# A change to a kernel

A Trainium2 kernel in raw Bass. Each change is traced through the code before it is run; then its result is given, and at the end why.

## The inputs

From the reference program:

~~~python
kernel_name = 'mk_gnn_preln_d1_gnn_r64_0878eb'
_drawn_inputs = setup_inputs
def setup_inputs(seed: int=0):
    np.random.seed(seed)
    _w = jnp.asarray
    def _rec_inputs():
        import jax
        import jax.numpy as jnp
        _gk = jax.random.key(seed)
        x = -0.000202 + 1 * jax.random.normal(jax.random.fold_in(_gk, 1), (100000, 64), jnp.float32)
        src = jax.random.randint(jax.random.fold_in(_gk, 2), (25000,), 0, 100000, jnp.int32)
        dst = jax.random.randint(jax.random.fold_in(_gk, 3), (25000,), 0, 100000, jnp.int32)
        _o = jnp.argsort(dst, stable=True)
        src = src[_o]
        dst = dst[_o]
        edge_attr_32 = 0.000189758 + 1.00013 * jax.random.normal(jax.random.fold_in(_gk, 11), (25000, 32), jnp.float32)
        return (x, src, dst, edge_attr_32)
    x, src, dst, edge_attr_32 = _rec_inputs()
    def _L0_gnn_setup():
        import jax, jax.numpy as jnp
        import numpy as np
        N_NODES = 100000
        N_EDGES = 25000
        NODE_F = 64
        EDGE_F = 32
        BN_EPS = 1e-05
        key = jax.random.key(seed)
        ks = jax.random.split(key, 8)
        in_dim = 2 * NODE_F + EDGE_F
        scale = 1.0 / np.sqrt(in_dim)
        return {'node_attrs': jax.random.normal(ks[0], (N_NODES, NODE_F), jnp.float32), 'edge_index': jax.random.randint(ks[1], (2, N_EDGES), 0, N_NODES, jnp.int64), 'edge_attrs': jax.random.normal(ks[2], (N_EDGES, EDGE_F), jnp.float32), 'W_f': jax.random.normal(ks[3], (in_dim, NODE_F), jnp.float32) * scale, 'b_f': jnp.zeros((NODE_F,), jnp.float32), 'W_s': jax.random.normal(ks[4], (in_dim, NODE_F), jnp.float32) * scale, 'b_s': jnp.zeros((NODE_F,), jnp.float32), 'gamma': jnp.ones((NODE_F,), jnp.float32), 'beta': jnp.zeros((NODE_F,), jnp.float32)}
    _L0_gnn_all = _L0_gnn_setup()
    _L0_gnn_in = {k: v for k, v in _L0_gnn_all.items() if k in ('W_f', 'b_f', 'W_s', 'b_s', 'gamma', 'beta')}
    del _L0_gnn_all
    return {'x': x, 'src': src, 'dst': dst, 'edge_attr_32': edge_attr_32, 'L0_gnn_W_f': _L0_gnn_in['W_f'], 'L0_gnn_b_f': _L0_gnn_in['b_f'], 'L0_gnn_W_s': _L0_gnn_in['W_s'], 'L0_gnn_b_s': _L0_gnn_in['b_s'], 'L0_gnn_gamma': _L0_gnn_in['gamma'], 'L0_gnn_beta': _L0_gnn_in['beta']}
def setup_inputs(seed=0):
    import zlib
    import numpy as np
    out = dict(_drawn_inputs(seed))
    spreads = {'L0_gnn_b_f': (0.0, 0.8),
     'L0_gnn_b_s': (0.0, 0.8),
     'L0_gnn_gamma': (1.0, 0.2),
     'L0_gnn_beta': (0.0, 0.1)}
    factors = {}
    for name, (base, spread) in spreads.items():
        noise = np.random.default_rng([zlib.crc32(name.encode()), seed]).standard_normal(out[name].shape)
        drawn = base * np.exp(spread * noise) if base else spread * noise
        out[name] = jnp.asarray(drawn.astype(out[name].dtype))
    for name, factor in factors.items():
        out[name] = (out[name] * factor).astype(out[name].dtype)
    return out
~~~

## The kernel

This version passes the check below. Parts that the changes do not touch are left out, as marked.

~~~python
import math
from contextlib import ExitStack
import concourse.bass as bass
from concourse import mybir
F32 = mybir.dt.float32
BF16 = mybir.dt.bfloat16
I32 = mybir.dt.int32
ALU = mybir.AluOpType
ACT = mybir.ActivationFunctionType
AX = mybir.AxisListType
P = 128
NODES, EDGES, F, EF = 100000, 25000, 64, 32
EPS = 1e-5
TILES = 4
# ... lines 15 to 20 left out
GROUPS = ALL_TILES // TILES
LAST = GROUPS - 1
# ... lines 23 to 25 left out
UNROLL = 6
ITERS = LAST // UNROLL
# ... lines 28 to 35 left out
LATE = 2
EARLY = GROUPS - LATE
LATE_TILES = LATE * TILES
# ... lines 39 to 45 left out
DUMP = (2 * TILES + 1) * P
FILL = 74
assert ALL_TILES == TILES * GROUPS and ITERS * UNROLL == LAST and UNROLL % SLOTS == 0 and UNROLL % G_SLOTS == 0
assert UNROLL % S_SLOTS == 0
assert 0 < LAST_ROWS < BULK and (N_REST + DUMP) % FILL == 0 and LATE == 2
assert (SPILL + 1 + SKEW) // UNROLL >= 1 and UNROLL % COMB_SLOTS == 0 and LATE <= UNROLL
S_BLK = 32
K_BLK = 32
BLOCKS = [(r, min(S_BLK, SPILL * BULK - r)) for r in range(0, SPILL * BULK, S_BLK)]
SPILLED_BLOCKS = len(BLOCKS)
BLOCKS += [(r, min(K_BLK, N_ROWS - r)) for r in range(SPILL * BULK, N_ROWS, K_BLK)]
NB = len(BLOCKS)
M_BUFS = 8
# ... lines 59 to 73 left out
LAST_PIECES = ((0, 16, 8), (16, 8, 0), (24, 5, 5))
SPLIT = 3
class Group:
# ... lines 77 to 84 left out
    def n(self):
        return self.it * UNROLL + self.off
    def slot(self, ring):
        return self.off % ring
    def uses(self, ring):
        return self.it * (UNROLL // ring) + self.off // ring
# ... lines 91 to 95 left out
    def late(self):
        return self.known and self.n >= EARLY
# ... lines 98 to 103 left out
def wait_group(eng, sem, g, per=1):
# ... lines 105 to 108 left out
def run_groups(eng, step, extra):
    for u in range(UNROLL):
        step(Group(0, u))
    with eng.Fori(1, ITERS) as it:
        for u in range(UNROLL):
            step(Group(it, u))
    for u in range(GROUPS - LAST + extra):
        step(Group(ITERS, u))
class Shared:
    pass
class Programs:
    def __init__(self, sync, gpsimd, vector, scalar, tensor):
        self.sync, self.gpsimd, self.vector, self.scalar, self.tensor = sync, gpsimd, vector, scalar, tensor
def carver(region):
    used = [0]
    def take(*shape, dt=F32):
        n = math.prod(shape)
        size = n if dt != BF16 else (n + 1) // 2
        part = region[:, used[0]:used[0] + size]
        used[0] += size
        assert used[0] <= region.shape[1], (used, region.shape)
        if dt != F32:
            part = part.bitcast(dt)
        if len(shape) == 2:
            part = part.rearrange("p (a b) -> p a b", b=shape[1])
        if len(shape) == 3:
            part = part.rearrange("p (a b c) -> p a b c", b=shape[1], c=shape[2])
        return part
    return take
def build(nc, x, src, dst, ea, w_f, b_f, w_s, b_s, gamma, beta, out, msgs, y_spill):
    x_rows = x[0:P * N_ROWS, :].rearrange("(p r) f -> p r f", p=P)
    ea_tiles = ea[0:P * E_COLS, :].rearrange("(p t) f -> p t f", p=P)
    m_rows = msgs[0:P * N_ROWS, :].rearrange("(p r) f -> p r f", p=P)
    out_rows = out[0:P * N_ROWS, :].rearrange("(p r) f -> p r f", p=P)
    src_rows = nc.dram_tensor("src_rows_dram", (ALL_TILES * P,), F32, kind="Internal").ap()
    with ExitStack() as outer:
        def sem(name):
            return outer.enter_context(nc.semaphore(name))
        def keep(name, shape, dt=F32):
            return outer.enter_context(nc.sbuf_tensor(name, shape, dt))
        at = Shared()
        at.y_kept = keep("y_kept", [P, KEPT_ROWS, F])
        at.ones = keep("ones", [P, P])
        at.ident = keep("ident", [P, P])
        at.eps_col = keep("eps_col", [P, 1])
        at.one_col = keep("one_col", [P, 1])
        at.msg_sum = keep("msg_sum", [P, F])
        at.small = keep("small", [P, 4])
        at.target = keep("target", [P, UNROLL, TILES], I32)
        at.late_comb = keep("late_comb", [P, LATE_TILES, F])
        late = keep("late", [P, 2 * LATE_TILES, F])
        at.late_msg = late[:, 0:LATE_TILES, :]
        at.was_read = late[:, LATE_TILES:2 * LATE_TILES, :]
# ... lines 162 to 167 stand in the diff
        at.ps_all = outer.enter_context(nc.psum_tensor("ps_all", [P, 2 * Y_ROWS, F], F32))
        at.accumulated = sem("accumulated")
        at.comb_copied = sem("comb_copied")
        at.target_done = sem("target_done")
        at.y_done = sem("y_done")
        at.z_turned = sem("z_turned")
        at.spilled = sem("spilled")
        at.sum_kept = sem("sum_kept")
        at.late_read = sem("late_read")
        one = stage_one(nc, sem, keep, at, x, src, dst, ea, w_f, b_f, w_s, b_s, msgs, y_spill, src_rows,
                        x_rows, ea_tiles, m_rows)
        two = stage_two(nc, sem, keep, at, msgs, y_spill, gamma, beta, out, m_rows, out_rows)
        block = outer.enter_context(nc.Block())
        @block.sync
        def _(sp):
            one.sync(sp)
            two.sync(sp)
        @block.gpsimd
        def _(pool):
            one.gpsimd(pool)
            two.gpsimd(pool)
        @block.vector
        def _(dve):
            one.vector(dve)
            two.vector(dve)
        @block.scalar
        def _(act):
            one.scalar(act)
            two.scalar(act)
        @block.tensor
        def _(pe):
            one.tensor(pe)
            two.tensor(pe)
def stage_one(nc, sem, keep, at, x, src, dst, ea, w_f, b_f, w_s, b_s, msgs, y_spill, src_rows,
              x_rows, ea_tiles, m_rows):
    y_kept, ones, ident, eps_col, one_col, msg_sum = at.y_kept, at.ones, at.ident, at.eps_col, at.one_col, at.msg_sum
    small, target = at.small, at.target
    late_comb, late_msg, late_ids = at.late_comb, at.late_msg, at.late_ids
    was_read = at.was_read
# ... lines 207 to 219 stand in the diff
    xn = then(SLOTS, BULK, F)
    xc = then(2, ROWS, F)
    eas = then(E_SLOTS, TILES, EF)
    row_ssq = then(ROWS)
    row_lnv = then(ROWS)
    ids = then(2, ALL_TILES, dt=I32)
    xg = then(G_SLOTS, GATHERED, F)
    cross = xg[:, :, :, :].rearrange("p s g f -> p (s g f)")[:, 0:TILES * TILES * P].rearrange(
        "p (b t e) -> p b t e", b=TILES, e=P)
    src_all = then(S_SLOTS, TILES, P)
    same = then(TILES * (TILES + 1) // 2, P)
    z_t = then(TILES, P)
    ea_t = then(P)
    spl = then(TILES, 2 * F)
    soft = then(TILES, 2 * F)
    gate = then(TILES, F)
    msg = then(TILES, F)
    comb = then(COMB_SLOTS, TILES, F)
    not_later = then(TILES, P, dt=BF16)
    ids_turned = gate[:, :, :].rearrange("p (h t) f -> p h (t f)", h=2)
    upto = same[:, 0, :]
    under_sums = carver(at.sums[:, :])
    w_z = under_sums(2 * F)
    w_e = under_sums(TILES, 2 * F)
    src_f = under_sums(ALL_TILES)
    real = under_sums(P)
    own = under_sums(UNROLL, TILES)
    ones_r = under_sums(P, dt=BF16)[0:SPLIT, :]
    b_cast = under_sums(2 * F, dt=BF16)[0:SPLIT, :]
    under_late = carver(at.before_bias)
    b_row = under_late(2 * F)[0:SPLIT, :]
    b_left = under_late(SPLIT, 2 * F)[0:SPLIT, :, :]
    b_part = under_late(SPLIT, 2 * F, dt=BF16)[0:SPLIT, :, :]
    sq = at.m_last[:, 0:ROWS, :]
    def bank(i):
        return at.ps_all[:, i * BANK_ROWS:(i + 1) * BANK_ROWS, :].rearrange("p r f -> p (r f)")
    ps_z = bank(0).rearrange("p (t e) -> p t e", e=P)
    ps_v = [bank(1 + i).rearrange("p (t f) -> p t f", f=2 * F) for i in range(2)]
    bank_k = bank(3).rearrange("p (t e) -> p t e", e=P)
    ps_upto = bank_k[:, 0, :]
    ps_ids = bank_k[:, 1:3, :]
    row_sum = bank_k[:, 3, 0:ROWS]
    bank_c = bank(4)
    ps_c = bank_c[:, 0:TILES * F].rearrange("p (t f) -> p t f", f=F)
    ps_e = bank_c[:, TILES * F:TILES * F + P]
    ps_sum = bank(5)[:, 0:TILES * F].rearrange("p (t f) -> p t f", f=F)
    ps_h = at.ps_all[:, 6 * BANK_ROWS:7 * BANK_ROWS, :]
# ... lines 267 to 270 left out
    def late_tiles(g):
        return slice((g.n - EARLY) * TILES, (g.n - EARLY + 1) * TILES)
    def msg_of(g):
        return late_msg[:, late_tiles(g), :] if g.late else msg[:, :, :]
    def comb_of(g):
        return late_comb[:, late_tiles(g), :] if g.late else comb[:, g.slot(COMB_SLOTS), :, :]
    def wait_slot(eng, g):
        if g.late:
            eng.wait_ge(slots_free, min(g.n + 1, COMB_SLOTS - 1 + EARLY))
# ... lines 280 to 333 left out
    def sync(sp):
# ... lines 335 to 351 left out
        def load_nodes(g):
# ... lines 353 to 360 left out
            else:
                sp.dma_start(xn[:, slot, :, :],
                             x_rows[:, bass.ds((g.n - SKEW) * BULK, BULK), :]).then_inc(x_loaded[slot], 16)
        def load_edges(g):
# ... lines 365 to 373 left out
            else:
                sp.dma_start(eas[:, slot, :, :],
                             ea_tiles[:, bass.ds(g.n * TILES, TILES), :]).then_inc(ea_loaded[slot], 16)
        def load_sources(g):
            wait_group(sp, same_done, g.back(S_SLOTS))
            wait_group(sp, not_later_done, g.back(S_SLOTS))
            sp.dma_start(src_all[:, g.slot(S_SLOTS), :, :].rearrange("p t e -> p (t e)"),
                         src_rows[bass.ds(g.n * TILES * P, TILES * P)].rearrange("(a n) -> a n", a=1)
# ... lines 382 to 390 left out
        def zero_table(u):
# ... lines 392 to 395 left out
            if u == ZERO_PARTS - 1:
# ... lines 397 to 400 left out
                sp.dma_start(msgs[P * N_ROWS:NODES + DUMP, :].rearrange("(p r) f -> p (r f)", p=FILL),
# ... lines 402 to 406 left out
        for u in range(SLOTS, UNROLL + 1):
# ... lines 408 to 411 left out
            if u < UNROLL:
                load(Group(0, u))
        with sp.Fori(1, ITERS) as it:
            for u in range(UNROLL):
# ... lines 416 to 418 left out
    def gpsimd(pool):
# ... lines 420 to 427 left out
        def gather(n, tiles):
            if n >= G_SLOTS:
                pool.wait_ge(centred, n - G_SLOTS + 1)
            for j in tiles:
                for c in range(2):
                    pool.indirect_dma_start(
                        xg[:, n % G_SLOTS, 2 * j + c, :], None, x,
                        bass.IndirectOffsetOnAxis(ap=ids[:, c, n * TILES + j:n * TILES + j + 1], axis=0),
                    ).then_inc(gathered[n % G_SLOTS], 16)
        def accumulate(n):
# ... lines 438 to 442 left out
            for j in range(TILES):
                pool.indirect_dma_start(
                    msgs, bass.IndirectOffsetOnAxis(ap=target[:, n % UNROLL, j:j + 1], axis=0),
                    comb[:, n % COMB_SLOTS, j, :], None, compute_op=ALU.add,
# ... lines 447 to 462 left out
        for n in range(behind, EARLY):
            accumulate(n)
        pool.wait_ge(late_listed, 1)
        pool.wait_ge(accumulated, 16 * TILES * EARLY)
        for t in range(LATE_TILES):
            pool.indirect_dma_start(
                was_read[:, t, :], None, msgs, bass.IndirectOffsetOnAxis(ap=late_ids[:, t:t + 1], axis=0),
            ).then_inc(late_read, 16)
    def vector(dve):
# ... lines 472 to 480 left out
        dve.tensor_reduce(small[:, 0:1], upto[:, :], AX.X, ALU.add).then_inc(prep, 1)
        dve.wait_ge(prep, 1)
        for j in range(TILES):
            dve.tensor_scalar(dump_row[:, j:j + 1], small[:, 0:1], float(NODES + P * j - 1), None, ALU.add)
            dve.tensor_scalar(dump_late[:, j:j + 1], small[:, 0:1], float(NODES + P * (TILES + 1 + j) - 1), None, ALU.add)
        dve.tensor_scalar(small[:, 1:2], small[:, 0:1], float(E_REST) + 0.5, None, ALU.is_lt)
        dve.tensor_scalar(small[:, 2:3], small[:, 0:1], float(NODES + TILES * P - 1), None, ALU.add)
        dve.tensor_copy(src_f[:, :], ids[:, 0, :]).then_inc(prep, 1)
        dve.wait_ge(prep, 2)
        dve.tensor_scalar(real[:, :], ones[:, :], small[:, 1:2], None, ALU.mult)
        dve.tensor_tensor(small[:, 3:4], src_f[:, E_COLS:ALL_TILES], small[:, 2:3],
                          ALU.subtract).then_inc(prep, 1)
        dve.wait_ge(prep, 3)
        dve.tensor_scalar(src_f[:, E_COLS:ALL_TILES], small[:, 3:4], small[:, 1:2], small[:, 2:3],
                          ALU.mult, ALU.add).then_inc(prep, 1)
        dve.wait_ge(prep, 4)
        dve.sem_inc(ids_ready, 1)
        dve.tensor_copy(late_ids[:, :], ids[:, 0, EARLY * TILES:ALL_TILES]).then_inc(late_listed, 1)
        dve.tensor_copy(own[:, 0, :], src_f[:, 0:TILES]).then_inc(own_staged, 1)
        def stage_sources(g):
            wait_group(dve, target_done, g.back(UNROLL))
            dve.tensor_copy(own[:, g.slot(UNROLL), :],
                            src_f[:, bass.ds(g.n * TILES, TILES)]).then_inc(own_staged, 1)
        def less_mean(g, rows, x_of):
            n = rows.stop - rows.start
            return dve.scalar_tensor_tensor(
                out=xc[:, g.slot(2), rows, :], in0=row_sum[:, rows].unsqueeze(2).to_broadcast([P, n, F]),
                scalar=-1.0 / F, in1=x_of, op0=ALU.mult, op1=ALU.add)
        def centre_nodes(g):
# ... lines 510 to 513 left out
            dve.tensor_reduce(row_sum[:, rows], xn[:, slot, :, :], AX.X, ALU.add).then_inc(nodes_summed, 1)
# ... lines 515 to 519 left out
        def centre_edges(g):
# ... lines 521 to 523 left out
            dve.tensor_reduce(row_sum[:, rows], xg[:, slot, :, :], AX.X, ALU.add).then_inc(edges_summed, 1)
# ... lines 525 to 527 left out
        def sum_squares(g):
# ... lines 529 to 531 left out
            dve.tensor_reduce(row_ssq[:, rows], sq[:, rows, :], AX.X, ALU.add).then_inc(ssq_done, 1)
        def count_not_later(g, b):
# ... lines 534 to 537 left out
            ins = dve.scalar_tensor_tensor(
                out=not_later[:, b, :], in0=src_all[:, slot, b, :], scalar=own[:, g.slot(UNROLL), b:b + 1],
                in1=ps_upto, op0=ALU.is_equal, op1=ALU.mult, accum_out=no_later[:, b:b + 1])
            if b == TILES - 1:
                ins.then_inc(not_later_done, 1)
        def later_ones(g):
# ... lines 544 to 546 left out
            dve.tensor_tensor(of_g[:, :], matches[:, :], no_later[:, :], ALU.subtract).then_inc(later_done, 1)
        def cross_source(g):
# ... lines 549 to 551 left out
            for b in range(TILES):
                ins = dve.scalar_tensor_tensor(
                    out=cross[:, b, :, :], in0=src_all[:, slot, :, :], scalar=own[:, before.slot(UNROLL), b:b + 1],
                    in1=ones[:, :].unsqueeze(1).to_broadcast([P, TILES, P]), op0=ALU.is_equal, op1=ALU.mult,
                    accum_out=in_last[:, b:b + 1])
            ins.then_inc(cross_done, 1)
        def later_in_last():
            dve.wait_ge(cross_done, 1)
            dve.wait_ge(later_done, LAST)
            dve.tensor_tensor(later_late[:, :], later_late[:, :], in_last[:, :], ALU.add).then_inc(later_joined, 1)
            dve.wait_ge(later_joined, 1)
        def targets(g):
            rows = own[:, g.slot(UNROLL), :]
            of_g = later_late if g.late and g.n < LAST else later
            dump = dump_late if g.late and g.n == LAST else dump_row
            wait_group(dve, moved_done, g.back(1))
            dve.tensor_tensor(gap[:, :], dump[:, :], rows, ALU.subtract).then_inc(gap_done, 1)
# ... lines 569 to 571 left out
            dve.scalar_tensor_tensor(out=moved[:, :], in0=of_g[:, :], scalar=0.5, in1=gap[:, :],
                                     op0=ALU.is_gt, op1=ALU.mult).then_inc(moved_done, 1)
            wait_group(dve, moved_done, g)
            wait_slot(dve, g)
            dve.tensor_tensor(target[:, g.slot(UNROLL), :], moved[:, :], rows, ALU.add).then_inc(target_done, 1)
        def softplus(g):
# ... lines 578 to 580 left out
            dve.scalar_tensor_tensor(out=soft[:, :, :], in0=ps_v[g.slot(2)][:, :, :], scalar=0.0, in1=spl[:, :, :],
                                     op0=ALU.max, op1=ALU.add).then_inc(soft_done, 1)
        def normalise(g):
# ... lines 584 to 588 left out
            dve.scalar_tensor_tensor(out=h, in0=h, scalar=0.0,
                                     in1=row_rstd[:, 0:GATHERED].unsqueeze(2).to_broadcast([P, GATHERED, F]),
                                     op0=ALU.max, op1=ALU.mult).then_inc(h_done, 1)
        def normalise_nodes(g, half):
# ... lines 593 to 598 left out
            dve.scalar_tensor_tensor(out=ps_h[:, :, :], in0=xc[:, g.slot(2), rows, :], scalar=0.0,
                                     in1=row_rstd[:, rows].unsqueeze(2).to_broadcast([P, n, F]),
                                     op0=ALU.max, op1=ALU.mult).then_inc(half_scaled, 1)
        def residual(g, spill, part):
# ... lines 603 to 615 left out
            ins = dve.tensor_tensor(y_kept[:, bass.ds(row, n), :], ps_h[:, piece * n:(piece + 1) * n, :],
                                    xn[:, g.slot(SLOTS), of_x, :], ALU.add)
# ... lines 618 to 621 left out
        def message(g):
            wait_group(dve, gate_done, g)
            wait_group(dve, comb_done, g.back(1))
            dve.tensor_tensor(msg_of(g), gate[:, :, :], soft[:, :, F:2 * F], ALU.mult).then_inc(msg_done, 1)
# ... lines 626 to 657 left out
        dve.tensor_scalar(w_z[:, 0:F], w_z[:, 0:F], -1.0, None, ALU.mult)
        dve.tensor_scalar(w_e[:, :, 0:F], w_e[:, :, 0:F], -1.0, None, ALU.mult)
        dve.tensor_scalar(b_row[:, 0:F], b_row[:, 0:F], -1.0, None, ALU.mult).then_inc(prep, 1)
        dve.memset(ones_r[:, :], 1.0)
        dve.wait_ge(prep, 5)
        for k in range(SPLIT):
            dve.tensor_copy(b_part[:, k, :], b_row[:, :] if k == 0 else b_left[:, k, :]).then_inc(prep, 1)
            dve.wait_ge(prep, 6 + 2 * k)
            if k < SPLIT - 1:
                dve.tensor_tensor(b_left[:, k + 1, :], b_row[:, :] if k == 0 else b_left[:, k, :],
                                  b_part[:, k, :], ALU.subtract).then_inc(prep, 1)
                dve.wait_ge(prep, 7 + 2 * k)
        for k in range(SPLIT):
            if k == 0:
                ins = dve.tensor_scalar(b_cast[:, :], b_part[:, k, :], ident[0:SPLIT, k:k + 1], None, ALU.mult)
            else:
                ins = dve.scalar_tensor_tensor(out=b_cast[:, :], in0=b_part[:, k, :],
                                               scalar=ident[0:SPLIT, k:k + 1], in1=b_cast[:, :],
                                               op0=ALU.mult, op1=ALU.add)
            ins.then_inc(prep, 1)
            dve.wait_ge(prep, 11 + k)
        for u in range(1, UNROLL):
            step(Group(0, u), True)
        mixed, first_kept = divmod(SPILL + 1 + SKEW, UNROLL)
        with dve.Fori(1, mixed) as it:
            for u in range(UNROLL):
                step(Group(it, u), True)
        for u in range(UNROLL):
            step(Group(mixed, u), u < first_kept)
        with dve.Fori(mixed + 1, ITERS) as it:
            for u in range(UNROLL):
# ... lines 689 to 692 left out
        dve.tensor_reduce(msg_sum[:, :], ps_sum[:, :, :].rearrange("p t f -> p f t"), AX.X,
                          ALU.add).then_inc(sum_kept, 1)
    def scalar(act):
# ... lines 696 to 754 left out
        def same_source(g):
# ... lines 756 to 759 left out
            for b in range(TILES):
                ins = act.activation(same_of(b, b, TILES), src_all[:, slot, b:TILES, :], ACT.Abs, scale=-1.0,
                                     bias=own[:, g.slot(UNROLL), b:b + 1])
# ... lines 763 to 773 left out
        def spill(g):
            wait_group(act, y_done, g)
            row = (g.n - SKEW) * BULK
            act.dma_start(y_spill[:, bass.ds(row, BULK), :],
                          y_kept[:, bass.ds(row, BULK), :]).then_inc(spilled, 16)
# ... lines 779 to 795 left out
        for u in range(UNROLL):
            step(Group(0, u), True)
        mixed, first_kept = divmod(SPILL + 1 + SKEW, UNROLL)
        with act.Fori(1, mixed) as it:
            for u in range(UNROLL):
                step(Group(it, u), True)
        for u in range(UNROLL):
            step(Group(mixed, u), u < first_kept)
        with act.Fori(mixed + 1, ITERS) as it:
            for u in range(UNROLL):
# ... lines 806 to 848 left out
            if joined:
                pe.wait_ge(cross_done, 1)
                for j in range(TILES):
                    for b in range(TILES):
                        pe.matmul(ps_c[:, j, :], cross[:, b, j, :], msg_of(g.back(1))[:, b, :],
                                  start=(b == 0), stop=False, skip_group_check=True)
            wait_group(pe, same_done, g)
            wait_group(pe, msg_done, g)
            for j in range(TILES):
                for b in range(j + 1):
                    pe.matmul(ps_c[:, j, :], same_of(b, j, j + 1)[:, 0, :], msg_of(g)[:, b, :],
                              start=(b == 0 and not joined), stop=(b == j), skip_group_check=joined)
            last = g.known and g.n == LAST
            whole = TILES - 1 if last else TILES
            ins = pe.matmul(ps_sum[:, 0:whole, :], ones[:, :], msg_of(g)[:, 0:whole, :], start=False, stop=True,
                            skip_group_check=True)
            if last:
                ins = pe.matmul(ps_sum[:, whole, :], real[:, :], msg_of(g)[:, whole, :], start=False, stop=True,
                                skip_group_check=True)
            ins.then_inc(comb_done, 1)
        def step(g):
            if g.back(3).exists():
                combine(g.back(3))
            if g.back(1).exists():
                turn_z(g.back(1))
                turn_edges(g.back(1))
                products(g.back(1))
        run_groups(pe, step, DRAIN)
    return Programs(sync, gpsimd, vector, scalar, tensor)
def stage_two(nc, sem, keep, at, msgs, y_spill, gamma, beta, out, m_rows, out_rows):
    y_kept, ones, ident, eps_col, msg_sum = at.y_kept, at.ones, at.ident, at.eps_col, at.msg_sum
    m_buf, m_last, ps_all, small, target = at.m_buf, at.m_last, at.ps_all, at.small, at.target
    late_comb, late_msg, late_out = at.late_comb, at.late_msg, at.late_out
    was_read = at.was_read
    accumulated, comb_copied, y_done, spilled = at.accumulated, at.comb_copied, at.y_done, at.spilled
    z_turned, sum_kept, late_read = at.z_turned, at.sum_kept, at.late_read
    sums = carver(at.sums[:, :])
    sq_acc = sums(BANK_ROWS, F)
    sq_row, gam, bet, mean, mean2, var, lnv, scale, shift = [sums(F) for _ in range(9)]
    gram_diag = sums(2, F)
    sq_tail = sums(F)
    m_rest = sums(F)[0:N_REST, :]
    corr_row = keep("corr_row", [P, F])
    left = sq_acc[:, 0:SPLIT, :]
    part = keep("part", [P, SPLIT, F], BF16)
    shift_row = keep("shift_row", [P, F], BF16)
    ones_b = keep("ones_b", [SPLIT, P], BF16)
# ... lines 896 to 901 stand in the diff
    ps_sq = [ps_all[:, i * BANK_ROWS:(i + 1) * BANK_ROWS, :] for i in SQ_BANKS]
    last_bank = (PSUM_BANKS - 1) * BANK_ROWS
    ps_gram = ps_all[:, last_bank:last_bank + 2, :].rearrange("p r f -> p (r f)")
    ps_tot = ps_all[:, last_bank + 2, :]
    m_loaded = [sem(f"m_loaded{i}") for i in range(M_BUFS)]
    last_loaded = [sem(f"last_loaded{i}") for i in range(len(LAST_PIECES))]
    rest_loaded = sem("rest_loaded")
    affine_loaded = sem("affine_loaded")
    y_loaded = [sem(f"y_loaded{i}") for i in range(SPILLED_BLOCKS)]
    rows_squared = sem("rows_squared")
    acc_cleared = sem("acc_cleared")
    rows_added = sem("rows_added")
    acc_reduced = sem("acc_reduced")
    tail_reduced = sem("tail_reduced")
    blank_set = sem("blank_set")
    banks_blank = sem("banks_blank")
    block_crossed = sem("block_crossed")
    diag_taken = sem("diag_taken")
    total_ready = sem("total_ready")
    var_ready = sem("var_ready")
    ln_ready = sem("ln_ready")
    rstd_ready = sem("rstd_ready")
    chain = sem("chain")
    shift_ready = sem("shift_ready")
    split_steps = sem("split_steps")
    split_done = sem("split_done")
    mean_taken = sem("mean_taken")
    scale_ready = sem("scale_ready")
    scaled = sem("scaled")
    y_copied = sem("y_copied")
    y_summed = sem("y_summed")
    added = sem("added")
    rest_done = sem("rest_done")
    stored = [sem(f"stored{i}") for i in range(M_BUFS + 1)]
    rest_stored = sem("rest_stored")
    corr_steps = sem("corr_steps")
    corr_done = sem("corr_done")
# ... lines 939 to 944 stand in the diff
    assert sum(n for _, n, _ in LAST_PIECES) == BLOCKS[-1][1]
    def pieces(b):
        n = BLOCKS[b][1]
        if b == NB - 1:
            return list(LAST_PIECES)
        if b >= NB - 1 - FEW_SQUARED:
            return [(0, n, FEW_ROWS)]
        return [(0, n, n * SQ_ROWS // S_BLK)]
    def wait_piece(eng, b, j):
        if b == NB - 1:
            eng.wait_ge(last_loaded[j], 16)
        else:
            eng.wait_ge(m_loaded[b % M_BUFS], 16 * (b // M_BUFS + 1))
    def m_scan(b, r, n):
        return m_last[:, r:r + n, :] if b == NB - 1 else m_buf[:, b % M_BUFS, r:r + n, :]
    chunks = [(b, r, min(BANK_ROWS, r0 + q - r), j) for b in range(NB) for j, (r0, _, q) in enumerate(pieces(b))
              for r in range(r0, r0 + q, BANK_ROWS)]
    def chunks_of(b):
        return len([c for c in chunks if c[0] <= b])
    held = list(range(NB - 1 - M_BUFS, NB - 1))
    order = held + [NB - 1] + list(range(SPILLED_BLOCKS, NB - 1 - M_BUFS)) + list(range(SPILLED_BLOCKS))
    assert len(order) == NB
    rest_row = (LAST - SPILL) * BULK + LAST_ROWS
    in_ring = [i for i in range(NB) if order[i] != NB - 1]
    def buf_of(i):
        return M_BUFS if order[i] == NB - 1 else held[in_ring.index(i) % M_BUFS] % M_BUFS
    def m_out(i, r, n):
        return m_last[:, r:r + n, :] if order[i] == NB - 1 else m_buf[:, buf_of(i), r:r + n, :]
    def wait_m(eng, i):
        if order[i] == NB - 1:
            for loaded in last_loaded:
                eng.wait_ge(loaded, 16)
        else:
            b = buf_of(i)
            loads = len([k for k in range(NB - 1) if k % M_BUFS == b]) + len(
                [k for k in in_ring[M_BUFS:] if k <= i and buf_of(k) == b])
            eng.wait_ge(m_loaded[b], 16 * loads)
    def stores_of(i):
        return len([k for k, _, _ in y_parts if k <= i and buf_of(k) == buf_of(i)])
    def y_of(b):
        n = BLOCKS[b][1]
        r0 = BLOCKS[b if b >= SPILLED_BLOCKS else order[takes[b]]][0] - SPILL * BULK
        return y_kept[:, r0:r0 + n, :]
    takes = {}
    for b in sorted(range(SPILLED_BLOCKS), key=lambda b: -BLOCKS[b][1]):
        takes[b] = min(i for i in range(NB) if order[i] >= SPILLED_BLOCKS and i not in takes.values()
                       and BLOCKS[order[i]][1] >= BLOCKS[b][1])
# ... lines 992 to 995 left out
    def part_rows(i):
        return {0: BANK_ROWS, 1: Y_ROWS // 2, NB - 2: BANK_ROWS, NB - 1: BANK_ROWS}.get(i, Y_ROWS)
# ... lines 998 to 1009 left out
    first_held = BLOCKS[held[0]][0]
    spare = BLOCKS[order[-1]][0] + y_parts[-1][1]
    assert y_parts[-1][0] == NB - 1 and y_parts[-1][2] >= LATE_TILES and order[-1] not in held
    def sync(sp):
        sp.wait_ge(accumulated, 16 * TILES * EARLY)
        sp.wait_ge(y_done, STEPS)
        sp.wait_ge(z_turned, GROUPS)
        for b, (r0, _) in enumerate(BLOCKS):
            if b == FREE_FIRST:
                sp.wait_ge(sum_kept, 1)
                sp.wait_ge(comb_copied, GROUPS)
                sp.dma_start(m_rest[:, :], msgs[P * N_ROWS:NODES, :]).then_inc(rest_loaded, 16)
            if M_BUFS <= b < NB - 1:
                sp.wait_ge(rows_squared, chunks_of(b - M_BUFS))
                sp.wait_ge(block_crossed, b - M_BUFS + 1)
            for j, (r, n, _) in enumerate(pieces(b)):
                sp.dma_start(m_scan(b, r, n), m_rows[:, r0 + r:r0 + r + n, :]
                             ).then_inc(last_loaded[j] if b == NB - 1 else m_loaded[b % M_BUFS], 16)
# ... lines 1028 to 1036 left out
        sp.wait_ge(late_added, 16 * LATE_TILES)
        sp.wait_ge(block_crossed, M_BUFS + 2)
        sp.dma_start(m_rest[:, :], msgs[P * N_ROWS:NODES, :]).then_inc(rest_loaded, 16)
        for k, i in enumerate(in_ring[M_BUFS:]):
            r0, n = BLOCKS[order[i]]
            sp.wait_ge(stored[buf_of(i)], 16 * stores_of(in_ring[k]))
            sp.dma_start(m_buf[:, buf_of(i), 0:n, :], m_rows[:, r0:r0 + n, :]).then_inc(m_loaded[buf_of(i)], 16)
            for b in y_loads[Y_AHEAD + k:Y_AHEAD + k + 1]:
                load_y(b)
    def scalar(act):
# ... lines 1047 to 1071 left out
        for k in range(-1, len(y_parts)):
            if k >= 0:
# ... lines 1074 to 1076 left out
                if k == len(y_parts) - 1:
                    act.wait_ge(patched, 16 * LATE_TILES)
# ... lines 1079 to 1086 left out
        for k in range(M_BUFS + 1):
            last = max(i for i in range(NB) if buf_of(i) == k)
            act.wait_ge(stored[k], 16 * stores_of(last))
        act.wait_ge(rest_stored, 16)
    def tensor(pe):
        def clear(bank):
            return pe.matmul(ps_all[:, bank * BANK_ROWS:(bank + 1) * BANK_ROWS, :], ones_b[:, :],
                             blank[:, :].unsqueeze(1).to_broadcast([SPLIT, BANK_ROWS, F]),
                             start=True, stop=True, skip_group_check=True)
        def add_row(k, weights, row):
            _, _, n = y_parts[k]
            pe.wait_ge(y_copied, k + 1)
            for c in range(0, n, BANK_ROWS):
                w = min(BANK_ROWS, n - c)
                ins = pe.matmul(ps_y(k)[:, c:c + w, :], weights, row.unsqueeze(1).to_broadcast([row.shape[0], w, F]),
                                start=False, stop=True, skip_group_check=True)
            ins.then_inc(y_summed, 1)
        def cross(rows, w, start):
            return pe.matmul(ps_gram[0:w, 0:w], rows, rows, start=start, stop=True, skip_group_check=True)
        pe.wait_ge(sum_kept, 1)
        pe.wait_ge(comb_copied, GROUPS)
        pe.wait_ge(blank_set, 1)
        for bank in range(PSUM_BANKS - 1):
            ins = clear(bank)
        ins.then_inc(banks_blank, 1)
        begun = False
        for b in range(NB):
            for j, (r0, n, q) in enumerate(pieces(b)):
                if q < n:
                    wait_piece(pe, b, j)
                for r in range(r0 + q, r0 + n, 2):
                    w = min(2, r0 + n - r)
                    ins = cross(m_scan(b, r, w).rearrange("p r f -> p (r f)"), w * F, not begun)
                    begun = True
            ins.then_inc(block_crossed, 1)
            if Y_BLOCK < b <= Y_BLOCK + Y_FIRST:
                pe.wait_ge(affine_loaded, 32)
                add_row(b - Y_BLOCK - 1, ones[0:1, :], bet[0:1, :])
            if b == M_BUFS:
                pe.wait_ge(rest_loaded, 16)
                cross(m_rest[:, :], F, False)
        pe.wait_ge(corr_done, 1)
        pe.wait_ge(acc_reduced, 1)
        pe.wait_ge(diag_taken, 1)
        pe.matmul(ps_tot, ones[:, :], corr_row[:, :], start=True, stop=False)
        pe.matmul(ps_tot, ones[:, :], sq_row[:, :], start=False, stop=False)
        for c in range(2):
            pe.matmul(ps_tot, ones[:, :], gram_diag[:, c, :], start=False, stop=False)
        pe.wait_ge(tail_reduced, 1)
        pe.matmul(ps_tot, ones[:, :], sq_tail[:, :], start=False, stop=True).then_inc(total_ready, 1)
        pe.wait_ge(var_ready, 1)
        clear(PSUM_BANKS - 1).then_inc(banks_blank, 1)
        for k in range(Y_FIRST, BETA_PARTS):
            add_row(k, ones[0:1, :], bet[0:1, :])
        pe.wait_ge(split_done, 1)
# ... lines 1142 to 1157 stand in the diff
                pool.indirect_dma_start(
# ... lines 1159 to 1164 stand in the diff
        pool.wait_ge(list_done, 1)
        for i in range(len(held) + 1):
            pool.wait_ge(stored[buf_of(i)], 16 * stores_of(i))
        for k in range(LATE):
            patch(k)
        pool.wait_ge(patched, 16 * LATE_TILES)
    def vector(dve):
        dve.memset(blank[:, :], 0.0)
        dve.memset(ones_b[:, :], 1.0).then_inc(blank_set, 1)
        dve.memset(sq_acc[:, :, :], 0.0).then_inc(acc_cleared, 1)
        dve.wait_ge(sum_kept, 1)
        dve.tensor_scalar(mean[:, :], msg_sum[:, :], 1.0 / NODES, None, ALU.mult).then_inc(chain, 1)
        dve.wait_ge(chain, 1)
        dve.tensor_tensor(mean2[:, :], mean[:, :], mean[:, :], ALU.mult).then_inc(chain, 1)
        dve.wait_ge(acc_cleared, 1)
        def take_mean(k):
            i, r, n = y_parts[k]
            m = m_out(i, r, n)
            dve.wait_ge(rows_squared, chunks_of(order[i]))
            dve.wait_ge(block_crossed, order[i] + 1)
            dve.tensor_tensor(m, m, mean[:, :].unsqueeze(1).to_broadcast([P, n, F]), ALU.subtract
                              ).then_inc(mean_taken, 1)
        def correct():
            dve.wait_ge(late_read, 16 * LATE_TILES)
            dve.scalar_tensor_tensor(out=was_read, in0=was_read, scalar=2.0, in1=late_comb[:, :, :],
                                     op0=ALU.mult, op1=ALU.add).then_inc(corr_steps, 1)
            dve.wait_ge(corr_steps, 1)
            dve.tensor_tensor(was_read, was_read, late_comb[:, :, :], ALU.mult).then_inc(corr_steps, 1)
            dve.wait_ge(corr_steps, 2)
            dve.wait_ge(nodes_marked, 1)
            dve.tensor_tensor(was_read, was_read, marked[:, :].unsqueeze(2).to_broadcast([P, LATE_TILES, F]),
                              ALU.mult).then_inc(corr_steps, 1)
            dve.wait_ge(corr_steps, 3)
            dve.tensor_reduce(corr_row[:, :], was_read.rearrange("p t f -> p f t"), AX.X, ALU.add
                              ).then_inc(corr_done, 1)
        def list_targets():
            for j in range(LATE_TILES):
                dve.tensor_scalar(spare_row[:, j:j + 1], small[:, 0:1], float(N_ROWS), float(spare + j - N_ROWS),
                                  ALU.mult, ALU.add)
            for k in range(LATE):
                ins = dve.tensor_copy(late_node[:, k * TILES:(k + 1) * TILES], target[:, (EARLY + k) % UNROLL, :])
            ins.then_inc(list_steps, 1)
            dve.wait_ge(list_steps, 1)
            dve.tensor_scalar(marked[:, :], late_node[:, :], NODES - 0.5, None, ALU.is_lt).then_inc(nodes_marked, 1)
            dve.tensor_scalar(late_q[:, :], late_node[:, :], 1.0 / N_ROWS, 0.5 / N_ROWS - 0.5, ALU.mult, ALU.add
                              ).then_inc(list_steps, 1)
            dve.wait_ge(list_steps, 2)
            dve.tensor_scalar(late_q[:, :], late_q[:, :], WHOLE, None, ALU.add).then_inc(list_steps, 1)
            dve.wait_ge(list_steps, 3)
            dve.tensor_scalar(late_q[:, :], late_q[:, :], -WHOLE, None, ALU.add).then_inc(list_steps, 1)
            dve.wait_ge(list_steps, 4)
            dve.scalar_tensor_tensor(out=late_row[:, :], in0=late_q[:, :], scalar=-float(N_ROWS), in1=late_node[:, :],
                                     op0=ALU.mult, op1=ALU.add).then_inc(list_steps, 1)
            dve.wait_ge(list_steps, 5)
            dve.tensor_scalar(late_row[:, :], late_row[:, :], first_held - 0.5, None, ALU.is_gt
                              ).then_inc(list_steps, 1)
# ... lines 1221 to 1230 stand in the diff
            dve.wait_ge(rows_squared, k + 1)
            if k:
                dve.wait_ge(rows_added, k)
            dve.tensor_tensor(sq_acc[:, 0:n, :], sq_acc[:, 0:n, :], ps_sq[k % len(ps_sq)][:, 0:n, :],
                              ALU.add).then_inc(rows_added, 1)
            if k + 1 == chunks_of(b) and b == LIST_AT:
                list_targets()
            if k + 1 == chunks_of(b) and b == CORRECT_AT:
                correct()
            if k + 1 == chunks_of(b) and order[0] + 1 <= b < order[0] + 1 + BETA_PARTS:
                take_mean(b - order[0] - 1)
        dve.wait_ge(rows_added, last)
        dve.tensor_reduce(sq_row[:, :], sq_acc[:, :, :].rearrange("p r f -> p f r"), AX.X,
                          ALU.add).then_inc(acc_reduced, 1)
        dve.wait_ge(block_crossed, NB)
        dve.tensor_tensor(gram_diag[:, :, :].rearrange("p r f -> p (r f)"), ps_gram, ident[:, :],
                          ALU.mult).then_inc(diag_taken, 1)
        dve.wait_ge(rows_squared, last + 1)
        n = chunks[last][2]
        dve.tensor_reduce(sq_tail[:, :], ps_sq[last % len(ps_sq)][:, 0:n, :].rearrange("p r f -> p f r"), AX.X,
                          ALU.add).then_inc(tail_reduced, 1)
        dve.wait_ge(chain, 2)
        dve.wait_ge(total_ready, 1)
        dve.scalar_tensor_tensor(out=var[:, :], in0=ps_tot, scalar=1.0 / NODES, in1=mean2[:, :],
                                 op0=ALU.mult, op1=ALU.subtract).then_inc(var_ready, 1)
        dve.wait_ge(rstd_ready, 1)
        dve.wait_ge(affine_loaded, 32)
        dve.tensor_tensor(scale[:, :], var[:, :], gam[:, :], ALU.mult).then_inc(scale_ready, 1)
        dve.wait_ge(scale_ready, 1)
        dve.tensor_tensor(mean2[:, :], mean[:, :], scale[:, :], ALU.mult).then_inc(chain, 1)
        dve.wait_ge(mean_taken, BETA_PARTS)
        def split_shift():
            dve.wait_ge(shift_ready, 1)
            for k in range(SPLIT):
                dve.tensor_copy(part[:, k, :], shift[:, :] if k == 0 else left[:, k, :]).then_inc(split_steps, 1)
                dve.wait_ge(split_steps, 1 + 2 * k)
                if k < SPLIT - 1:
                    dve.tensor_tensor(left[:, k + 1, :], shift[:, :] if k == 0 else left[:, k, :], part[:, k, :],
                                      ALU.subtract).then_inc(split_steps, 1)
                    dve.wait_ge(split_steps, 2 + 2 * k)
            for k in range(SPLIT):
                if k == 0:
                    ins = dve.tensor_scalar(shift_row[:, :], part[:, k, :], ident[:, k:k + 1], None, ALU.mult)
                else:
                    ins = dve.scalar_tensor_tensor(out=shift_row[:, :], in0=part[:, k, :], scalar=ident[:, k:k + 1],
                                                   in1=shift_row[:, :], op0=ALU.mult, op1=ALU.add)
                ins.then_inc(split_done if k == SPLIT - 1 else split_steps, 1)
                if k < SPLIT - 1:
                    dve.wait_ge(split_steps, 2 * SPLIT + k)
        for k, (i, r, n) in enumerate(y_parts):
# ... lines 1281 to 1284 left out
            dve.tensor_tensor(m, m, scale[:, :].unsqueeze(1).to_broadcast([P, n, F]), ALU.mult).then_inc(scaled, 1)
            if k == 0:
                dve.wait_ge(chain, 3)
                dve.tensor_tensor(shift[:, :], bet[:, :], mean2[:, :], ALU.subtract).then_inc(shift_ready, 1)
            dve.wait_ge(scaled, k + 1)
            dve.wait_ge(y_summed, k + 1)
            dve.tensor_tensor(m, m, ps_y(k), ALU.add).then_inc(added, 1)
            if i == len(held) - 1 and y_parts[k + 1][0] > i:
                dve.wait_ge(late_added, 16 * LATE_TILES)
                dve.tensor_tensor(late_comb[:, :, :], late_comb[:, :, :],
                                  scale[:, :].unsqueeze(1).to_broadcast([P, LATE_TILES, F]), ALU.mult
                                  ).then_inc(late_scaled, 1)
        dve.wait_ge(rest_loaded, 32)
        dve.tensor_tensor(m_rest[:, :], m_rest[:, :], scale[0:N_REST, :], ALU.mult).then_inc(rest_done, 1)
        dve.wait_ge(rest_done, 1)
        dve.tensor_tensor(m_rest[:, :], m_rest[:, :], y_kept[0:N_REST, rest_row, :], ALU.add).then_inc(rest_done, 1)
        dve.wait_ge(rest_done, 2)
        dve.tensor_tensor(m_rest[:, :], m_rest[:, :], shift[0:N_REST, :], ALU.add).then_inc(rest_done, 1)
# ... lines 1303 to 1305 left out
def kernel(**inputs):
# ... lines 1307 to 1316 left out
    msgs = nc.dram_tensor("msgs_dram", (NODES + DUMP, F), F32, kind="Internal").ap()
    y_spill = nc.dram_tensor("y_spill_dram", (P, SPILL * BULK, F), F32, kind="Internal").ap()
    build(nc, *args, out, msgs, y_spill)
    r = _run(nc, [arrays], core_ids=[0])
    return r.results[0]["out_dram"]
~~~

## The check

Each version is built for the chip and then run in the instruction-level simulator with its race detector on. The run must end, and the outputs must be finite and agree with the reference within bounds. A version can fail by a data race, a semaphore race, a deadlock, NaN or inf, wrong values, a read of memory that it has not written, or a refusal by the build. The simulator fills memory that was never written with NaN and refuses most reads of bytes that still belong to an earlier tile.

## Change 1, to the kernel above

~~~diff
--- before.py
+++ after.py
@@ -162,6 +162,7 @@
         at.before_bias = late[:, :, :].rearrange("p t f -> p (t f)")
         at.late_ids = keep("late_ids", [P, LATE_TILES], I32)
         at.late_out = keep("late_out", [P, LATE_TILES], I32)
+        at.late_dump = keep("late_dump", [P, LATE, TILES])
         at.m_buf = keep("m_buf", [P, M_BUFS, S_BLK, F])
         at.m_last = keep("m_last", [P, BLOCKS[-1][1], F])
         at.sums = keep("sums", [P, 21 * F])
@@ -207,13 +208,13 @@
     accumulated, comb_copied, target_done, y_done = at.accumulated, at.comb_copied, at.target_done, at.y_done
     z_turned, spilled, sum_kept, late_read = at.z_turned, at.spilled, at.sum_kept, at.late_read
     zeros = y_kept[:, KEPT_ROWS - BULK:KEPT_ROWS, :].rearrange("p r f -> p (r f)")
-    dump_row = keep("dump_row", [P, TILES])
+    dump_row = at.late_dump[:, 0, :]
     matches = keep("matches", [P, TILES])
     no_later = keep("no_later", [P, TILES])
     later = keep("later", [P, TILES])
     gap = keep("gap", [P, TILES])
     moved = keep("moved", [P, TILES])
-    dump_late = keep("dump_late", [P, TILES])
+    dump_late = at.late_dump[:, 1, :]
     later_late = keep("later_late", [P, TILES])
     in_last = keep("in_last", [P, TILES])
     then = carver(at.m_buf[:, :, :, :].rearrange("p b r f -> p (b r f)"))
@@ -896,6 +897,7 @@
     blank = keep("blank", [SPLIT, F], BF16)
     late_node = keep("late_node", [P, LATE_TILES])
     marked = keep("marked", [P, LATE_TILES])
+    late_add = keep("late_add", [P, LATE_TILES], I32)
     late_q = keep("late_q", [P, LATE_TILES])
     late_row = keep("late_row", [P, LATE_TILES])
     spare_row = keep("spare_row", [P, LATE_TILES])
@@ -939,6 +941,7 @@
     nodes_marked = sem("nodes_marked")
     list_steps = sem("list_steps")
     list_done = sem("list_done")
+    table_listed = sem("table_listed")
     late_added = sem("late_added")
     late_scaled = sem("late_scaled")
     patched = sem("patched")
@@ -1142,16 +1145,11 @@
         for k in range(BETA_PARTS, len(y_parts)):
             add_row(k, ones_b[:, :], shift_row[0:SPLIT, :])
     def gpsimd(pool):
-        for b in range(M_BUFS):
-            pool.wait_ge(m_loaded[b], 16 * len(range(b, NB - 1, M_BUFS)))
-        for loaded in last_loaded:
-            pool.wait_ge(loaded, 16)
-        pool.wait_ge(rest_loaded, 16)
         def add_late(k):
-            for j in range(TILES):
+            for t in range(k * TILES, (k + 1) * TILES):
                 pool.indirect_dma_start(
-                    msgs, bass.IndirectOffsetOnAxis(ap=target[:, (EARLY + k) % UNROLL, j:j + 1], axis=0),
-                    late_comb[:, k * TILES + j, :], None, compute_op=ALU.add,
+                    msgs, bass.IndirectOffsetOnAxis(ap=late_add[:, t:t + 1], axis=0),
+                    late_comb[:, t, :], None, compute_op=ALU.add,
                 ).then_inc(late_added, 16)
         def patch(k):
             for t in range(k * TILES, (k + 1) * TILES):
@@ -1159,6 +1157,11 @@
                     out, bass.IndirectOffsetOnAxis(ap=late_out[:, t:t + 1], axis=0),
                     late_comb[:, t, :], None, compute_op=ALU.add,
                 ).then_inc(patched, 16)
+        pool.wait_ge(late_read, 16 * LATE_TILES)
+        pool.wait_ge(table_listed, 1)
+        pool.wait_ge(rest_loaded, 16)
+        for b in range(M_BUFS):
+            pool.wait_ge(m_loaded[b], 16 * len(range(b, held[0], M_BUFS)))
         for k in range(LATE):
             add_late(k)
         pool.wait_ge(late_scaled, 1)
@@ -1221,10 +1224,18 @@
             dve.wait_ge(list_steps, 6)
             dve.scalar_tensor_tensor(out=late_row[:, :], in0=late_q[:, :], scalar=P - 0.5, in1=late_row[:, :],
                                      op0=ALU.is_lt, op1=ALU.mult).then_inc(list_steps, 1)
+            dve.wait_ge(list_steps, 7)
+            dump = at.late_dump[:, :, :].rearrange("p k t -> p (k t)")
+            dve.tensor_tensor(late_q[:, :], dump, late_node[:, :], ALU.subtract).then_inc(list_steps, 1)
+            dve.wait_ge(list_steps, 8)
+            dve.tensor_tensor(late_q[:, :], late_q[:, :], late_row[:, :], ALU.mult).then_inc(list_steps, 1)
+            dve.wait_ge(list_steps, 9)
+            dve.tensor_tensor(late_add[:, :], late_q[:, :], late_node[:, :], ALU.add).then_inc(table_listed, 1)
+            dve.wait_ge(table_listed, 1)
             dve.tensor_tensor(late_node[:, :], late_node[:, :], spare_row[:, :], ALU.subtract).then_inc(list_steps, 1)
-            dve.wait_ge(list_steps, 8)
+            dve.wait_ge(list_steps, 10)
             dve.tensor_tensor(late_node[:, :], late_node[:, :], late_row[:, :], ALU.mult).then_inc(list_steps, 1)
-            dve.wait_ge(list_steps, 9)
+            dve.wait_ge(list_steps, 11)
             dve.tensor_tensor(late_out[:, :], late_node[:, :], spare_row[:, :], ALU.add).then_inc(list_done, 1)
         last = len(chunks) - 1
         for k, (b, _, n, _) in enumerate(chunks[:last]):
~~~

### Trace

1. The hunks, in order.
- Hunk 1 adds the SBUF tensor `late_dump` [P, 2, 4] fp32.
- Hunk 2 makes `dump_row` and `dump_late` its two halves.
- Hunk 3 adds `late_add` [P, 8] I32.
- Hunk 4 adds the semaphore `table_listed`.
- Hunk 5 removes three pool waits (full `m_loaded`, every `last_loaded`, `rest_loaded`) and makes `add_late` index `msgs` by `late_add`.
- Hunk 6 adds pool waits on `late_read`, `table_listed`, `rest_loaded` and a reduced `m_loaded`.
- Hunk 7 adds three VectorE instructions to `list_targets` and renumbers `list_steps`.

2. `late_dump`. Stage one writes every column of both halves in `for j in range(TILES)` on VectorE. The `tensor_copy` into `src_f` after that loop increments `prep`, and `dve.wait_ge(prep, 2)` follows, long before `list_targets` reads `dump`. The flattened shape (k t) is 8 columns, matching `late_node`. By declared sizes, net SBUF growth is 32 bytes per partition for `late_add`, and one semaphore is added.

3. The `list_steps` count. The copy gives 1, the three `late_q` steps 2, 3, 4, `late_row` 5, `is_gt` 6, `is_lt`/`mult` 7. The new wait for 7 precedes the overwrite of `late_q`, which the seventh step reads. The subtract gives 8, the multiply 9, and `late_add` raises `table_listed`. VectorE waits on it before overwriting `late_node`. Then come 10 and 11, each waited for. Every value has a single producer in order, so no wait is ambiguous.

4. The operands. `tensor_tensor` with fp32 inputs and an I32 output in SBUF is a VectorE op on whole numbers. The Trainium skill, "VectorE: DVE Perf Modes", states fp32 compute with integers exact below 2^24, and the largest index is below 100000 + 1152. All inputs start at partition 0. `late_add` is fully written before the pool passes `table_listed`.

5. The meaning of `late_add`. It equals `late_node + late_row * (dump - late_node)`. `late_row` is 1 when the row within the partition is at least `first_held` and the quotient is below 128. Such entries go to a dump row. All others keep `late_node`: rows of blocks before `held[0]`, the rest rows from `P * N_ROWS`, and entries already moved to a dump row.

6. Are indices unique in one DMA? With `small[:, 0]` = p + 1 (inferred from the `- 1` terms), `dump_row` column j holds NODES + 128j + p, and `dump_late` holds NODES + 128(5 + j) + p. `targets` uses the same two tensors for groups EARLY and LAST, so partition p of tile t has one dump row whichever rule moved it. The two ranges are disjoint, and the largest row, NODES + 1151, lies inside `NODES + DUMP`. Padding edges use NODES + 512 + p, a third range. No new repeat arises.

7. Values. Held rows no longer receive the late add in `msgs`. The reloads in `in_ring[M_BUFS:]` cover `order` from index 9 on, blocks below `held[0]` only, plus `m_rest`. Held blocks and the last block get their late part through `patch` into `out`. Nothing reads held rows of `msgs` again, so the numbers stand when each add follows the scan load of its row.

8. The removed waits against the new ones. Before, the pool waited for 16 × len(range(b, NB − 1, 8)) on each `m_loaded[b]`, meaning all scan loads, and for the three `last_loaded`. `held` has exactly 8 blocks, one per buffer, so len(range(b, held[0], 8)) is one fewer for every b. As an example, take N_ROWS = 781 (100000 // 128; the definition is left out) and NB near 25. Then held is 16..23, the old wait is 48 and the new wait is 32. The pool passes once blocks 0..15 have landed. Is the smaller value ambiguous? The load of block b + 8 is issued only after `rows_squared` and `block_crossed` for block b, whose consumers waited for its full 16. So one DMA per semaphore is in flight and 32 is reached only by the second load. No semaphore race follows.

9. What `add_late` now overlaps. The sync queue goes on with `sp.dma_start(m_scan(b, r, n), m_rows[...])` for held blocks and for the three pieces of block NB − 1, all reading `msgs`. The pool's remaining waits:
- `late_read` is raised by its own stage-one gathers.
- `rest_loaded` is raised at `b == FREE_FIRST`, early in the scan.
- `table_listed` is raised at `b == LIST_AT`.

LIST_AT is left out. The printed loop runs over `chunks[:last]` and tests `k + 1 == chunks_of(b)`, so it cannot fire for b = NB − 1. Even the latest legal value, NB − 2, gives no wait on all of `last_loaded`. `list_targets` must also precede `correct` (`nodes_marked`) on the same engine. So no printed line orders the scatter after the last block's loads, and for an earlier LIST_AT none orders it after the held loads.

10. Do those accesses share bytes? The Trainium skill, "DMA: Bandwidth & Descriptors", says an accumulating DMA reads and rewrites its destination with nothing holding the bytes, and only the earlier DMA's semaphore orders it. By step 5 the rows really written are non-held rows, rest rows and dump rows. The overlapping loads read rows at or above `first_held` in partitions 0..127. By actual address the two sets are disjoint. The declared destination, however, is the whole tensor `msgs`, which contains every row those loads read. Whether the detector takes an indirect DMA's footprint from the indices or from the declared operand, the Trainium skill does not say.

11. Evidence on that point in the passing code. `accumulate` issues four scatters into `msgs` per group with no wait inside the loop, and `add_late` issues eight with no wait between them. With the whole tensor as footprint, these eight writes would overlap each other unordered, yet that version passes. The targets are made distinct by the dump-row logic, including `cross_source` across the two late groups. This fits a footprint taken from the indices. It is an inference, because same-queue DMAs could be treated differently.

12. Is the redirect exact at the edges? Row `first_held` passes `is_gt first_held - 0.5`, and row `first_held − 1` lies in block held[0] − 1, whose load the new wait covers. Rest nodes have quotient 128 and stay in place, ordered by `rest_loaded >= 16`. The second rest load waits for `late_added`, so 16 is unambiguous.

13. Other readers and writers around the earlier scatter.
- The gathers into `was_read` read `msgs` at `late_ids`, and the new `late_read` wait for 128 closes that.
- Stage-one accumulates into dump rows are covered by `pool.wait_ge(accumulated, 16 * TILES * EARLY)`.
- `late_comb` must be complete: `rest_loaded` follows `sp.wait_ge(comb_copied, GROUPS)`.
- `correct` only reads `late_comb`, and its scaling waits for `late_added`.

14. Deadlock? `table_listed` needs only scan progress on VectorE, and in the printed lines the scan loads depend on the pool's stage-one work (`accumulated`) but not on its stage-two work. `sp.wait_ge(late_added, ...)` comes after all scan loads. No cycle forms.

15. Weighing. Counts, values and first writes close. The riskiest new access is the scatter into `msgs` beside the held and last-block loads. It is closed by data rather than a wait: the line writing `late_add` sends those rows to dump rows, and the reduced `m_loaded` wait covers the rest. The forecast is a pass, with a data race report as the remaining risk.

Verdict before the run: it passes the check (chance of passing: 77 in 100).

### Result

The version passed the check. It also gave the right result on a Trainium2 chip.

## Why change 1 passed

A near version failed with a data race:

~~~text
RaceCondition: Single-core race (core 0)
WRITE(late_q) without proper synchronization with prior op READ(late_q) which is DVE instruction #1210, but this WRITE is only synchronized with DVE instructions through #1209.
Prior Instruction I-4710 : DVE TensorScalarPtr wait:S[list_steps]>=6 out=[dt.float32@late_row_set:[[8, 128], [1, 8]]] in=[dt.float32@late_q_set:[[8, 128], [1, 8]], 127.5, dt.float32@late_row_set:[[8, 128], [1, 8]]] op0=AluOpType.is_lt reverse0=False op1=AluOpType.mult reverse1=False apply_transpose=False is_tensor_scalar_addr=False is_scalar_tensor_tensor=True is_tensor_tensor_scan=False negate_second_output=False  update:S[list_steps]++1
[cut]
~~~

From that version to this one:

~~~diff
--- before.py
+++ after.py
@@ -1225,4 +1225,5 @@
             dve.scalar_tensor_tensor(out=late_row[:, :], in0=late_q[:, :], scalar=P - 0.5, in1=late_row[:, :],
                                      op0=ALU.is_lt, op1=ALU.mult).then_inc(list_steps, 1)
+            dve.wait_ge(list_steps, 7)
             dump = at.late_dump[:, :, :].rearrange("p k t -> p (k t)")
             dve.tensor_tensor(late_q[:, :], dump, late_node[:, :], ALU.subtract).then_inc(list_steps, 1)
~~~

The change makes `late_q` a reused buffer. The `is_lt`/`mult` instruction reads it (`in0=late_q[:, :]`) and raises `list_steps` to 7. The next VectorE instruction, `dve.tensor_tensor(late_q[:, :], dump, late_node[:, :], ALU.subtract)`, overwrites it. `dve.wait_ge(list_steps, 7)` between them keeps this right.

The near version lacks only that line. Its message names the reader, I-4710 (`wait:S[list_steps]>=6`, reading `late_q_set`, DVE instruction #1210), and says the write is synchronized only through #1209, the point the wait for 6 reaches. The writer's text is cut; by the printed code it is the subtract, the one later write of `late_q` that does not stand behind the wait for 8. The rule comes from the message: a VectorE write over bytes that an earlier VectorE instruction reads needs a wait that covers that instruction's completion, or an explicit drain, and queue order does not count. The Trainium skill, "VectorE: DVE Perf Modes", measures stale data for same-engine read-after-write only. No chip run of the near version is shown.

Before the change no wait for 7 was needed, because the next instruction touched only `late_node` and `spare_row`, and nothing wrote `late_q` again.

The other exposed place is the earlier scatter into `msgs`. `late_add` sends held and last-block rows to dump rows, and the waits on `m_loaded`, `rest_loaded` and `late_read` cover the rows still written.

The trace in hindsight. Step 3 closed the hazard the near version shows: its count gives 7 to the instruction reading `late_q`, with the wait before the overwrite. Steps 5, 8, 12 and 13 closed the scatter.

The doubt of steps 10 and 11 is settled for this run: the detector reported nothing between the scatter and the held or last-block loads. That fits a footprint taken from the indices but does not prove it.

Step 6 inferred `small[:, 0]` = p + 1. Step 8 assumed N_ROWS = 781 and NB near 25; "one fewer" holds regardless. Step 9 lacked `LIST_AT`. Step 11 inferred from partly printed code, and step 14 saw only part of the sync program.

To carry over. When a change inserts VectorE instructions that reuse a scratch tensor as output, find the last instruction that reads that tensor and check for a wait on its semaphore value before the overwrite, even on the same engine. Then recount every later wait on that semaphore.
